# A change to a kernel

A Trainium2 kernel in raw Bass. Each change is traced through the code before it is run; then its result is given, and at the end why.

## The inputs

From the reference program:

~~~python
kernel_name = 'mk_adaln_d2_jaxref_r8_193ed4'
~~~

The reference program's inputs, by name, type and shape:

~~~text
L0_attn_x: float32 [4, 1024, 128]
L0_attn_Wk: float32 [128, 128]
L0_attn_bk: float32 [128]
L0_attn_Wv: float32 [128, 512]
L0_attn_bv: float32 [512]
L0_attn_Wf: float32 [512, 128]
L0_attn_bf: float32 [128]
L0_ffn_router_w: float32 [8, 128]
L0_ffn_router_bias: float32 [8]
L0_ffn_sw1: float32 [128, 256]
L0_ffn_sw3: float32 [128, 256]
L0_ffn_sw2: float32 [256, 128]
L0_ffn_ew1: float32 [8, 128, 128]
L0_ffn_ew2: float32 [8, 128, 128]
L0_c: float32 [4, 128]
L0_wmod: float32 [128, 768]
L1_attn_qkv_w: float32 [384, 128]
L1_attn_proj_w: float32 [128, 128]
L1_attn_proj_b: float32 [128]
L1_attn_curvature: float32 [1, 4, 1, 1]
L1_ffn_router_w: float32 [16, 128]
L1_ffn_bias: float32 [16]
L1_ffn_gate_w: float32 [16, 128, 128]
L1_ffn_up_w: float32 [16, 128, 128]
L1_ffn_down_w: float32 [16, 128, 128]
L1_ffn_sh_gate_w: float32 [128, 256]
L1_ffn_sh_up_w: float32 [128, 256]
L1_ffn_sh_down_w: float32 [256, 128]
L1_c: float32 [4, 128]
L1_wmod: float32 [128, 768]
~~~

## The kernel

This version passes the check below. Parts that the changes do not touch are left out, as marked.

~~~python
from contextlib import ExitStack
import numpy as np
import concourse.bass as bass
from concourse import mybir
P = 128
B, N, D = 4, 1024, 128
NT = N // P
CH = 512
NC = N // CH
HEADS, HD = 16, 8
UNITS = HEADS // 4
SLOTS = 3
# ... lines 13 to 17 left out
LN_EPS = 1e-5
MASK = -1e38
ARG_GAP = float(np.float32(1.0 + 1e-07) - np.float32(1.0))
HYP_EPS = 1e-06
NORM_EPS = 1e-24
HYP_UNIT = 3
LOW, HIGH = -3e38, 3e38
# ... lines 25 to 27 left out
STEPS = []
# ... lines 29 to 33 left out
PIECES = []
# ... lines 35 to 81 left out
OUTS = [output_order(l) for l in range(2)]
def side_plan(l, more):
# ... lines 84 to 127 left out
    for p in sorted(plan):
        items = []
        for kind, what in plan[p]:
            on_pe = kind not in ("maxima", "maxima1", "maxima2", "stats0", "norm0")
            items.append((kind, n if on_pe else None, what))
# ... lines 133 to 141 left out
class Guest:
    def __init__(self, parts):
        self.parts = parts
        self.place = next(parts, None)
    def until(self, place):
# ... lines 147 to 152 stand in the diff
class Ffn:
    def __init__(self, name, experts, gated):
        self.name, self.experts, self.gated = name, experts, gated
        self.work = [("shared", f, c) for f in range(2) for c in range(NC)]
        self.work += [("expert", e, c) for c in range(NC) for e in range(experts)]
        self.first = [2 * NC + experts * c for c in range(NC)]
        self.last = [2 * NC + experts * (c + 1) - 1 for c in range(NC)]
# ... lines 160 to 165 stand in the diff
            return ctx.enter_context(nc.sbuf_tensor(name, shape, dt))
        def sem(name):
            s = ctx.enter_context(nc.semaphore(name))
            loop_sems.append(s)
            return s
# ... lines 171 to 180 stand in the diff
            return a.rearrange("e p m -> p e m")
        weight("wk", [P, D], ins["Wk"])
        weight("wv", [P, 512], ins["Wv"])
        weight("wf", [P, 4, D], blocks(ins["Wf"]))
        weight("q", [P, D], ins["wq"])
        weight("qs", [P, D], ins["wqs"])
        weight("k", [P, D], ins["wk1"])
        weight("ks", [P, D], ins["wks"])
        weight("v", [P, D], ins["wv1"])
        weight("proj", [P, D], ins["proj"])
        for l, p in ((0, "L0"), (1, "L1")):
            e = FFN[l].experts
            weight(f"router{l}", [P, e], ins[p + "_router"])
            weight(f"rbias{l}", [P, e], ins[p + "_rbias"].rearrange("(a e) -> a e", a=1).broadcast_to([P, e]))
            weight(f"shg{l}", [P, 256], ins[p + "_shg"])
            weight(f"shu{l}", [P, 256], ins[p + "_shu"])
            weight(f"shd{l}", [P, 2, D], blocks(ins[p + "_shd"]))
            weight(f"gate{l}", [P, e, P], experts(ins[p + "_gate"]))
# ... lines 199 to 209 left out
        cols = w["cols"]
        C_BK, C_BF, C_PB, C_QS, C_COS, C_BV = 0, 1, 2, 4, 5, 8
        identb = sb("identb", [P, P], BF16)
        maskqk = sb("maskqk", [P, P], BF16)
        ones32 = sb("ones32", [P, 32])
        consts = sb("consts", [P, 8])
        mod = sb("mod", [P, 2, 6, B])
        hyp = sb("hyp", [P, 8])
        curvb = sb("curvb", [P, 4])
        xTs = sb("xT", [P, 2, N])
        hTs = sb("hT", [P, 2, N])
        xin = sb("xin", [P, NT, D])
        xn = sb("xn", [P, NT, D])
        kT = sb("kT", [P, N])
        st = sb("st", [P, NT, 6])
        mv = sb("mv", [P, NT, 2])
        sd = sb("sd", [P, 2, NT])
        qop = sb("qop", [P, SLOTS, 4, N], BF16)
        kop = sb("kop", [P, SLOTS, 4, N], BF16)
        vt = sb("vt", [P, NT, HEADS * 32])
        pr = sb("pr", [P, 3, 4, CH])
# ... lines 231 to 235 left out
        nm = sb("nm", [P, 2, 32])
        nr = sb("nr", [P, 3, 32])
        nmp = sb("nmp", [P, 96], BF16)
# ... lines 239 to 245 stand in the diff
        gb = wb[:, 1]
        parts = wb[:].rearrange("p a b c -> p (a b c)").bitcast(BF16)[:, 0:6 * N].rearrange(
            "p (s i n) -> p s i n", s=2, i=3)
        parts0 = on[:, 1:4, :].rearrange("p a n -> p (a n)").bitcast(BF16).rearrange("p (s i n) -> p s i n", s=2, i=3)
        tmp = xn[:].rearrange("p t d -> p (t d)")
        kin = xin[:].rearrange("p t d -> p (t d)")
        F = [wb[:, 1, 2:4].rearrange("p a n -> p (a n)"), on[:, 2, :]]
        squares = [rsb[:], pr[:, 0, 0:2]]
        cmpa = pr[:, 0].rearrange("p a b -> p (a b)")
        def xT(b):
            return xTs[:, b % 2, :]
        def hT(b):
            return hTs[:, b % 2, :]
        def hyp_x(k):
            c, _, q0, wd, _ = STEPS[k // 2]
            return wb[:, 0, 2 * (k % 2):2 * (k % 2) + 2, q0 - c * CH:q0 - c * CH + wd]
        def hyp_z(b, k):
            c, _, q0, wd, _ = STEPS[k // 2]
            z = (hT(b).rearrange("p (j n) -> p j n", j=2), tmp.rearrange("p (j n) -> p j n", j=2), rsb[:],
                 wb[:, 1, 0:2], wb[:, 1, 2:4])[k % HYP_RING]
            return z[:, :, q0 - c * CH:q0 - c * CH + wd]
        fa, fh = pr[:, 1, 0:3], pr[:, 2, 0:3]
        ft = (on[:, 0, 0:CH], on[:, 0, CH:2 * CH], pr[:, 1, 3])
# ... lines 269 to 273 left out
        def gb_count(l, b, n):
            return 16 * ((n + (0 if l or not b else FFN[1].experts * NC)) // 4 + 1)
        hmax_dram = nc.dram_tensor("hmax_scratch", [NC, 4, N], F32, kind="Internal").ap()
# ... lines 277 to 356 stand in the diff
        ln_std = [sem(f"ln{n}_std") for n in range(4)]
        ln_norm = [sem(f"ln{n}_norm") for n in range(4)]
        ln_back = [None] + [sem(f"ln{n}_back") for n in range(1, 4)]
        h_ready = [None] + [sem(f"h{n}_ready") for n in range(1, 4)]
        ln_eps = sem('ln_eps')
        dve_chain, act_chain = sem("dve_chain"), sem("act_chain")
        class Attn:
            def __init__(self, l):
                n = f"a{l}_"
                if l:
                    self.proj, self.proj_used = sem(n + "proj"), sem(n + "proj_used")
# ... lines 368 to 386 left out
        at = [Attn(0), Attn(1)]
# ... lines 388 to 414 left out
        def chunk(t, c):
            return t[:, c * CH:(c + 1) * CH]
        def tensor_program(pe, b):
            def turn_tiles(src, bank, done, first=None):
                for t in range(NT):
                    if first:
                        first(t)
                    mm = pe.transpose(ps[:, bank + t // 4, (t % 4) * P:(t % 4 + 1) * P], src(t), w["ident"][:])
                    if t % 4 == 3:
                        mm.then_inc(done, 1)
            def layer_norm(n, b):
                turn_tiles(lambda t: xT(b)[:, t * P:(t + 1) * P], 0, ln_tok[n],
                           (lambda t: pe.wait_ge(x_for[n], t // 4 + 1)) if n < 3 else None)
                turn_tiles(lambda t: xn[:, t, :], 2, ln_back[n],
                           lambda t: pe.wait_ge(ln_norm[n], t + 1))
            def project(wt, c, bank, done):
                pe.matmul(ps[:, bank, :], wt, chunk(hT(b), c), start=True, stop=True).then_inc(done, 1)
            def attention(l):
                a = at[l]
                more = b > 0 if l == 0 else b + 1 < B
                def count(kind, what):
                    return side_count(l, more, kind, what)
# ... lines 437 to 445 stand in the diff
                        n0, n1 = (("q", "qs"), ("k", "ks"))[i]
                        if i:
                            pe.wait_ge(a.proj_used, c + 1)
                        else:
                            pe.wait_ge(h_ready[2], c + 1)
                        project(w[n0][:], c, 4 + c, a.proj)
                        project(w[n1][:], c, 6 + c, a.proj)
# ... lines 453 to 491 left out
                def side_job(kind, g, what):
# ... lines 493 to 499 left out
                    if kind == "piece":
                        u, j, p = what
                        qb, k0, wd, _ = PIECES[p]
# ... lines 503 to 669 left out
                if l:
                    turns = [count("turn", (i, u, c)) for i, (_, u, c) in enumerate(OUTS[l])]
                    for t in range(NT):
                        pe.wait_ge(a.side_out, max(n for n, x in zip(turns, OUTS[l]) if x[2] == t // 4))
                        mm = pe.transpose(ps[:, t // 4, (t % 4) * P:(t % 4 + 1) * P], kT[:, t * P:(t + 1) * P],
                                          w["ident"][:])
                        if t % 4 == 3:
                            mm.then_inc(y_turn, 1)
                    for c in range(NC):
                        pe.wait_ge(y_T, c + 1)
                        pe.matmul(ps[:, 2 + c, :], w["proj"][:], chunk(hT(b), c), start=True,
# ... lines 681 to 686 stand in the diff
                            mm = pe.matmul(ps[:, c, :], w["wf"][:, u, :], on[:, u, c * CH:(c + 1) * CH],
                                           start=u == 0, stop=u == UNITS - 1)
                        mm.then_inc(a.final, 1)
            def ffn(l, b, guest):
                f, g = FFN[l], fs[l]
                E, R = f.experts, len(f.gate_banks)
                for t in range(NT):
                    pe.wait_ge(h_ready[2 * l + 1], t // 4 + 1)
                    mm = pe.matmul(ps[:, 7, t * E:(t + 1) * E], hT(b)[:, t * P:(t + 1) * P], w[f"router{l}"][:],
                                   start=True, stop=True)
                mm.then_inc(g.logits, 1)
                def gates(c):
                    pe.wait_ge(g.parts, c + 1)
                    for t in range(4):
                        mm = pe.transpose(ps[0:E, 7, t * P:(t + 1) * P], lg[:, 3, 4 * c + t, 0:E], w["ident"][:])
# ... lines 702 to 753 left out
        def scalar_program(act, b):
            chain = [0]
            def exp_tables():
                nc.scalar.preload_act_table_set("natural_log_exp_and_others")
            def link(i):
                chain[0] += 1
                i.then_inc(act_chain, 1)
                act.wait_ge(act_chain, chain[0])
            def layer_norm(n, b):
                l, j = n // 2, 3 * (n % 2)
                exp_tables()
                for c in range(NC):
                    act.wait_ge(ln_back[n], c + 1)
                    nc.scalar.activation(chunk(hT(b), c), ps[:, 2 + c, :], ACT.Identity,
                                         scale=mod[:, l, j + 1, b:b + 1],
                                         bias=mod[:, l, j, b:b + 1]).then_inc(h_ready[n], 1)
            def values_out():
                a = at[0]
# ... lines 772 to 778 stand in the diff
                    act.wait_ge(norm_ready, 2 * i + c + 1)
                    nc.scalar.activation(squares[i][:, c, :], chunk((on[:, 0, :], kT[:])[i], c),
                                         ACT.Square).then_inc(sq_ready, 1)
                def factor(i, c):
                    n = 2 * i + c
                    r = chunk(F[i], c)
                    act.wait_ge(ss_ready, n + 1)
                    nc.scalar.activation(r, ps[:, (6 if i else 0) + c, :], ACT.Relu,
                                         bias=consts[:, 5:6]).then_inc(ss_cl, 1)
                    act.wait_ge(ss_cl, n + 1)
                    link(nc.scalar.activation(r, r, ACT.Ln, bias=consts[:, 4:5]))
                    nc.scalar.activation(r, r, ACT.Exp, scale=consts[:, 6:7]).then_inc(factors, 1)
# ... lines 791 to 798 left out
                nc.scalar.copy(tA, ps[:, 2, 0:64]).then_inc(t_col, 1)
# ... lines 800 to 802 left out
                nc.scalar.activation(tR, tR, ACT.Exp, scale=-0.5).then_inc(t_inv, 1)
                act.wait_ge(v_ones, 1)
                for c in range(NC):
                    act.wait_ge(a.vps, c + 1)
                    for t in range(4):
                        ins_ = nc.scalar.copy(vt[:, 4 * c + t, :].rearrange("p (h e) -> p h e", e=32)[:, :, 0:HD],
                                              ps[:, 4 + c, t * P:(t + 1) * P].rearrange("p (h e) -> p h e", e=HD))
                    ins_.then_inc(a.v, 1)
                act.wait_ge(t_ps, 1)
                nc.scalar.copy(trow[0].rearrange("p (a b) -> p a b", a=2), ps[0:36, 2:4, :]).then_inc(t_row, 1)
                act.wait_ge(t_ps, 2)
                act.wait_ge(scaled, 2)
                nc.scalar.copy(trow[1].rearrange("p (a b) -> p a b", a=2), ps[0:36, 6:8, :]).then_inc(t_krow, 1)
            def attention(l):
# ... lines 817 to 820 left out
                def std0(c):
                    y = sd[:, 0, 4 * c:4 * c + 4]
                    act.wait_ge(ln_var[0], c + 1)
                    link(nc.scalar.activation(y, mv[:, 4 * c:4 * c + 4, 1], ACT.Ln, bias=consts[:, 0:1]))
                    nc.scalar.activation(y, y, ACT.Exp, scale=-0.5).then_inc(ln_std[0], 1)
                def sums_out(u, c):
# ... lines 827 to 830 left out
                    nc.scalar.activation(rsb[:, i % 2, :], ps[:, 5, :], ACT.Ln).then_inc(a.s_out, 1)
                    act.wait_ge(a.s_out, i + 1)
                    nc.scalar.activation(rsb[:, i % 2, :], rsb[:, i % 2, :], ACT.Exp, scale=-1.0).then_inc(a.rs, 1)
                def hyp_max_root(c):
# ... lines 835 to 837 left out
                    nc.scalar.activation(z, z, ACT.Exp, scale=0.5).then_inc(hyp_s, 1)
                def hyp_max(c):
# ... lines 840 to 842 left out
                    for j in range(4):
                        ins_ = nc.scalar.activation(z[:, j], z[:, j], ACT.Ln, scale=hyp[:, 4 + j:5 + j],
                                                    bias=consts[:, 2:3])
                    link(ins_)
                    nc.scalar.activation(z, z, ACT.Exp, scale=-1.0).then_inc(hyp_s, 1)
                def hyp_root(k):
# ... lines 849 to 851 left out
                    nc.scalar.activation(z, z, ACT.Exp, scale=0.5).then_inc(h_root, 1)
                def hyp_log(k):
                    z = hyp_z(b, k)
                    act.wait_ge(h_sum, k + 1)
                    nc.scalar.activation(z, z, ACT.Ln, bias=consts[:, 1:2]).then_inc(h_log, 1)
                def hyp_score(k):
# ... lines 858 to 860 left out
                    nc.scalar.activation(z, z, ACT.Exp, scale=-1.0).then_inc(h_score, 1)
# ... lines 862 to 865 left out
                def std_exp(g):
                    u, s = divmod(g, NS)
                    c, kb, q0, wd, _ = STEPS[s]
# ... lines 869 to 905 left out
                if l == 0:
                    sums_out(UNITS - 1, 1)
                    for c in range(NC):
                        for u in range(UNITS):
                            act.wait_ge(a.on, NC * u + c + 1)
                            nc.scalar.activation(chunk(on[:, u, :], c), chunk(on[:, u, :], c), ACT.Gelu,
                                                 bias=cols[:, C_BV + u:C_BV + u + 1]).then_inc(a.gelu, 1)
# ... lines 913 to 951 left out
        def vector_program(dve, b):
            chain = [0]
            def link(i):
                chain[0] += 1
                i.then_inc(dve_chain, 1)
                dve.wait_ge(dve_chain, chain[0])
# ... lines 958 to 965 left out
            def layer_norm(n):
                def tile(t):
                    return ps[:, t // 4, (t % 4) * P:(t % 4 + 1) * P]
                for c in range(NC):
                    dve.wait_ge(ln_tok[n], c + 1)
                    for t in range(4 * c, 4 * c + 4):
                        ins_ = nc.vector.bn_stats(st[:, t, :], tile(t))
                    link(ins_)
                    for t in range(4 * c, 4 * c + 4):
                        ins_ = nc.vector.bn_aggr(mv[:, t, :], st[:, t, :])
# ... lines 976 to 995 left out
            def prepare():
# ... lines 997 to 1000 left out
                for i in range(2):
                    for c in range(NC):
                        dve.wait_ge(a.proj, 4 * i + 2 * c + 2)
                        nc.vector.tensor_tensor(chunk(dsts[i], c), ps[:, 4 + c, :], chunk(cos, c), ALU.mult)
                        ins_ = nc.vector.tensor_tensor(chunk(tmp, c), ps[:, 6 + c, :], chunk(sin, c), ALU.mult)
# ... lines 1006 to 1009 left out
                for i in range(2):
                    dve.wait_ge(factors, 2 * i + 2)
                    if i == 0:
                        ins_ = nc.vector.scalar_tensor_tensor(out=q0, in0=q0, scalar=cols[:, C_QS:C_QS + 1], in1=F[0],
# ... lines 1014 to 1019 left out
            def attention(l):
# ... lines 1021 to 1066 left out
                def side_job(kind, g, what):
# ... lines 1068 to 1096 left out
                    if kind == "piece":
                        u, j, p = what
                        qb, k0, wd, col = PIECES[p]
                        ins_ = nc.vector.tensor_reduce(mx[:, nth(l, u) % 2, j, qb, col % 2:col % 2 + 1],
                                                       ps[:, bank, 0:wd], AX.X, ALU.max, negate=True)
                    elif kind == "max":
                        u, chunks = what
                        i = MAXES[l].index(what)
                        if is_hyp(l, u):
                            if chunks[0]:
                                dve.wait_ge(hm_stored, 16)
                            ins_ = nc.vector.tensor_copy(hrow[:], ps[0:32, bank, 0:P])
                        else:
                            if i and not is_hyp(l, MAXES[l][i - 1][0]):
                                dve.wait_ge(a.maxrow[MAXES[l][i - 1][0]], 48)
                            ins_ = nc.vector.tensor_copy(mrow[:], ps[0:96, bank, 0:P])
# ... lines 1113 to 1117 left out
                    elif kind == "xT":
                        ins_ = nc.vector.tensor_copy(chunk(xT(b + 1), what[0]), ps[:, bank, :])
                    elif kind == "hT":
                        ins_ = nc.vector.tensor_scalar(chunk(hT(b + 1), what[0]), ps[:, bank, :],
                                                       mod[:, 0, 1, b + 1:b + 2], mod[:, 0, 0, b + 1:b + 2],
                                                       ALU.mult, ALU.add)
                    elif kind == "kp":
                        ins_ = nc.vector.tensor_scalar(chunk(kin, what[0]), ps[:, bank, :], cols[:, C_BK:C_BK + 1],
                                                       None, ALU.add)
                    else:
# ... lines 1128 to 1133 left out
                        for j in range(4):
                            ins_ = nc.vector.tensor_tensor(y[:, 4 * c:4 * c + 4, u, j, :], o[:, :, j, 0:HD],
                                                           rec[:, :, j:j + 1].broadcast_to([P, 4, HD]), ALU.mult)
                    ins_.then_inc(a.side_out, 1)
                def outputs_out(i):
                    _, u, c = OUTS[l][i]
# ... lines 1140 to 1149 left out
                def hyp_arg(k):
                    c, kb, q0, wd, _ = STEPS[k // 2]
# ... lines 1152 to 1163 left out
                def hyp_shift(k):
                    c, kb, q0, wd, _ = STEPS[k // 2]
# ... lines 1166 to 1219 left out
                link(nc.vector.tensor_tensor(dst, dst, w["after"][:, 16 - E:16].unsqueeze(1).broadcast_to([P, T, E]),
                                             ALU.add))
                link(nc.vector.tensor_scalar(dst, dst, k - 0.5, None, ALU.is_lt))
            def route(l, c, stage):
# ... lines 1224 to 1258 left out
                elif stage == 2 and l:
                    for t in range(T):
                        ins_ = nc.vector.max(best[:, t], vals[:, t])
                    link(ins_)
                    link(nc.vector.memset(best[:, :, 4:8], LOW))
                    for t in range(T):
                        ins_ = nc.vector.match_replace(marked[:, t], best[:, t], vals[:, t], HIGH)
# ... lines 1266 to 1285 left out
            def ffn(l, b, guest):
                f, g = FFN[l], fs[l]
                def update(c):
                    dve.wait_ge(g.down, f.last[c] + 1)
                    nc.vector.scalar_tensor_tensor(out=chunk(xT(b), c), in0=ps[:, c, :], scalar=mod[:, l, 5, b:b + 1],
                                                   in1=chunk(xT(b), c), op0=ALU.mult, op1=ALU.add).then_inc(g.x, 1)
# ... lines 1292 to 1320 left out
            first = Guest(attention(0)) if b < B else nobody
            if b:
                layer_norm(3)
                first.until(-2)
                ffn(1, b - 1, first)
# ... lines 1326 to 1331 stand in the diff
                Guest(attention(1)).until(LAST + 1)
                return
            for c in range(NC):
                dve.wait_ge(s_out_tok, c + 1)
                nc.vector.tensor_copy(xn[:, 4 * c:4 * c + 4, :].rearrange("p t d -> p (t d)"),
                                      ps[:, 2 + c, :]).then_inc(x_out, 1)
        def pool_program(pool, b):
            chain = [0]
# ... lines 1340 to 1355 left out
            def cut(l, g):
                c, kb, q0, wd, diag = STEPS[g % NS]
                if diag:
                    past = pr[:, g % 3, :, q0 - c * CH:q0 - c * CH + P]
                    pool.wait_ge(at[l].exps, 2 * (g + 1))
                    nc.gpsimd.affine_select(past, past, [[0, 4], [1, P]], ALU.is_ge, 0.0, base=0,
                                            channel_multiplier=-1).then_inc(at[l].cut, 1)
# ... lines 1363 to 1368 left out
            def scale_out(u, c):
                i = NC * u + c
                pool.wait_ge(at[0].o_out, i + 1)
                pool.wait_ge(at[0].rs, i + 1)
                nc.gpsimd.tensor_tensor(on[:, u, c * CH:(c + 1) * CH], osb[:, i % 2, :], rsb[:, i % 2, :],
                                        ALU.mult).then_inc(at[0].on, 1)
            def rstd(n):
                for c in range(NC):
                    pool.wait_ge(ln_var[n], c + 1)
                    v = sd[:, 0, 4 * c:4 * c + 4]
                    nc.gpsimd.tensor_scalar(v, mv[:, 4 * c:4 * c + 4, 1], LN_EPS, None, ALU.add).then_inc(ln_eps, 1)
                    chain[0] += 1
                    pool.wait_ge(ln_eps, chain[0])
                    nc.gpsimd.tensor_tensor(sd[:, 1, 4 * c:4 * c + 4], v, consts[:, 3:4].broadcast_to([P, 4]),
                                            ALU.pow).then_inc(ln_std[n], 1)
            def geometry():
                done = [0]
                def link(i):
                    done[0] += 1
                    i.then_inc(t_chain, 1)
                    pool.wait_ge(t_chain, done[0])
                pool.wait_ge(t_col, 1)
                nc.gpsimd.tensor_tensor(tA.rearrange("p (n h) -> p n h", h=4), tA.rearrange("p (n h) -> p n h", h=4),
                                        hyp[:, 0:4].unsqueeze(1).broadcast_to([P, 16, 4]), ALU.add).then_inc(t_sum, 1)
# ... lines 1393 to 1404 left out
                src, r = by_tile(tT), by_tile(tU)
# ... lines 1406 to 1410 left out
                for i in range(3):
                    nc.gpsimd.tensor_copy(q9[:, :, i], tp[:, :, 0])
                    ins_ = nc.gpsimd.tensor_copy(k9[:, :, i], tp[:, :, 1, i].unsqueeze(2).broadcast_to([P, NT, 3, 4]))
# ... lines 1414 to 1448 left out
        def sync_program(sp, b):
            def load_rows(l, u, side, i):
                heads = slice(4 * u, 4 * u + 4)
                if side:
                    src = kparts[l, :, :, heads, :].rearrange("i d h n -> (i d) (h n)").unsqueeze(1)
                    sp.dma_start(kop[0:PAIRS, slot(l, u), :, :].rearrange("p h n -> p (h n)"),
                                 src.broadcast_to([3 * HD, 3, 4 * N])).then_inc(at[l].ops[u], 16)
                else:
                    src = qparts[l, :, :, heads, :].rearrange("d i h n -> (d i) (h n)")
                    sp.dma_start(qop[24 * i:24 * i + 24, slot(l, u), :, :].rearrange("p h n -> p (h n)"),
                                 src).then_inc(at[l].ops[u], 16)
# ... lines 1460 to 1463 left out
            def store_heads(l, side, i, heads):
                dst = kparts[l, i] if side else qparts[l, :, i]
                return sp.dma_start(dst[:, heads].rearrange("d h n -> h d n"),
                                    parts[HD * heads.start:HD * heads.stop, side, i])
            def store_hyp(side):
                for i in range(3):
                    sp.wait_ge(at[1].parts, 3 * side + i + 1)
                    store_heads(1, side, i, slice(12, 16)).then_inc(hyp_stored[side], 16)
            def load_geometry():
                for op, rows, ready in ((qop, trow[0], t_row), (kop, trow[1], t_krow)):
                    sp.wait_ge(ready, 1)
                    sp.dma_start(op[TROW:TROW + 9, slot(1, HYP_UNIT), :, :], rows).then_inc(at[1].ops[HYP_UNIT], 16)
            def store_parts(l, side, first, p):
                for i in range(3):
                    sp.wait_ge(at[l].parts, first + i + 1)
                    dst = kparts[l, i] if side else qparts[l, :, i]
                    sp.dma_start(dst.rearrange("d h n -> h d n"), p[:, i]).then_inc(at[l].stored[side], 16)
            def gate_rows(l, guest):
                f, g = FFN[l], fs[l]
                guest.until(-2)
                for c in range(NC):
# ... lines 1485 to 1487 left out
                    for e in range(f.experts):
# ... lines 1489 to 1491 left out
                        sp.dma_start(gb[:, n % 4, :], gates_dram[l, c, e:e + 1, :].broadcast_to([P, CH])).then_inc(
                            gb_in[n % 4], 16)
                        guest.until(n)
            def operands0():
# ... lines 1496 to 1499 left out
                sp.wait_ge(at[0].stored[1], 48)
                load_rows(0, 0, 1, 0)
                yield 5
                sp.wait_ge(at[0].stored[0], 48)
# ... lines 1504 to 1508 left out
                if b + 1 < B:
                    sp.dma_start(xin[:], ins["x"][b + 1].rearrange("(t p) d -> p t d", p=P)).then_inc(x_in, 16)
            def send_maxima(l, more, u, chunks):
                sp.wait_ge(at[l].side_out, side_count(l, more, "max", (u, chunks)))
                for i in range(3):
                    r = MAXROW + i
                    sp.dma_start(qop[r:r + 1, slot(l, u), :, :].rearrange("p j (q n) -> p (j q) n", n=P),
                                 mrow[32 * i:32 * i + 32, :]).then_inc(at[l].maxrow[u], 16)
            def store_out():
                for c in range(NC):
                    sp.wait_ge(at[0].side_out, side_count(0, True, "out", (c,)))
                    sp.dma_start(out[b - 1, c * CH:(c + 1) * CH, :].rearrange("(t p) d -> p t d", p=P),
                                 xn[:, 4 * c:4 * c + 4, :]).then_inc(x_done, 16)
            def spread_hyp_maxima(c):
                sp.wait_ge(at[1].side_out, side_count(1, b + 1 < B, "max", (HYP_UNIT, (c,))))
# ... lines 1524 to 1526 left out
                sp.dma_start(nbc[:, :, c * CH:(c + 1) * CH], rows.broadcast_to([P, 4, CH])).then_inc(hm_in[c], 16)
            nobody = Guest(iter(()))
            if b == B:
# ... lines 1530 to 1533 left out
                                 xn[:, 4 * c:4 * c + 4, :]).then_inc(x_done, 16)
                sp.wait_ge(x_done, 32)
                return
            first = Guest(operands0())
# ... lines 1538 to 1543 stand in the diff
            send_maxima(0, b > 0, 1, BOTH)
            sp.wait_ge(at[0].pv, NS)
            load_unit(0, 3)
            for u in (2, 3):
                send_maxima(0, b > 0, u, BOTH)
            sp.wait_ge(at[0].x, NC)
            sp.dma_start(cos, ins["cos"]).then_inc(tables, 16)
            sp.dma_start(qop[MAXROW:MAXROW + 3, slot(1, HYP_UNIT), :, :], ins["onerow"]).then_inc(
                at[1].ops[HYP_UNIT], 16)
            sp.dma_start(sin, ins["sin"]).then_inc(tables, 16)
# ... lines 1554 to 1562 left out
            for side in range(2):
                for i in range(3):
                    store_heads(1, side, i, slice(0, 12)).then_inc(at[1].stored[side], 16)
            for u in (0, 1):
                for side in range(2):
                    if u == 0:
                        sp.wait_ge(at[1].stored[side], 48)
# ... lines 1570 to 1573 left out
            send_maxima(1, b + 1 < B, 1, BOTH)
            sp.wait_ge(at[1].pv, NS)
            load_unit(1, 2)
            send_maxima(1, b + 1 < B, 2, BOTH)
            if b:
                sp.wait_ge(x_done, 32)
        first_sem, last_sem = loop_sems[0].num, loop_sems[-1].num
# ... lines 1581 to 1596 stand in the diff
                    if t % 4 == 3:
                        mm.then_inc(ln_back[1], 1)
                for c in range(NC):
# ... lines 1600 to 1620 stand in the diff
                def link(i):
# ... lines 1622 to 1627 stand in the diff
                link(ins_)
                for t in range(NT):
                    ins_ = nc.vector.bn_aggr(mv[:, t, :], st[:, t, :])
                ins_.then_inc(ln_var[0], 1)
                y, z, v = sd[:, 0, :], sd[:, 1, :], mv[:, :, 1]
                dve.wait_ge(ln_std[0], 1)
                link(nc.vector.tensor_tensor(z, y, y, ALU.mult))
                link(nc.vector.scalar_tensor_tensor(out=z, in0=v, scalar=LN_EPS, in1=z, op0=ALU.add, op1=ALU.mult))
                link(nc.vector.tensor_scalar(z, z, -0.5, 1.5, ALU.mult, ALU.add))
                link(nc.vector.tensor_tensor(z, z, y, ALU.mult))
                dve.wait_ge(ln_tok[1], 1)
# ... lines 1639 to 1646 stand in the diff
                @block.sync
                def _(sp):
                    sync_program(sp, b)
                @block.tensor
                def _(pe):
                    tensor_program(pe, b)
                @block.scalar
                def _(act):
                    scalar_program(act, b)
                @block.vector
                def _(dve):
                    vector_program(dve, b)
                @block.gpsimd
                def _(pool):
                    pool_program(pool, b)
            next_batch()
def kernel(**inputs):
# ... lines 1664 to 1674 left out
    cols = np.zeros((P, 16), np.float32)
# ... lines 1676 to 1679 left out
    curv = a["L1_attn_curvature"].reshape(-1)
    cols[:, 0], cols[:, 1], cols[:, 2] = a["L0_attn_bk"], a["L0_attn_bf"], a["L1_attn_proj_b"]
    cols[:, 4] = 1.0 / np.sqrt(HD)
    cols[cosine, 4] = np.sqrt(HD)
    cols[hyper, 4] = np.repeat(curv, HD)
# ... lines 1685 to 1718 left out
    ins = {n: nc.dram_tensor("in_" + n, v.shape, mybir.dt.from_np(v.dtype), kind="ExternalInput").ap()
# ... lines 1720 to 1724 left out
~~~

## The check

Each version is built for the chip and then run in the instruction-level simulator with its race detector on. The run must end, and the outputs must be finite and agree with the reference within bounds. A version can fail by a data race, a semaphore race, a deadlock, NaN or inf, wrong values, a read of memory that it has not written, or a refusal by the build. The simulator fills memory that was never written with NaN and refuses most reads of bytes that still belong to an earlier tile.

## Change 1, to the kernel above

~~~diff
--- before.py
+++ after.py
@@ -147,6 +147,10 @@
         while self.place is not None and self.place <= place:
             self.place = next(self.parts, None)
 V_FROM, PIECES_FROM, LOADS_FROM, LAST = 0, 9, 6, 99
+def v_banks(b):
+    return 1 if b else 2
+def v_bank(b, t):
+    return 6 if b else 4 + t % 2
 def piece_place(n):
     return PIECES_FROM + n // 2
 MAXIMA_AT = piece_place(4 * NP_ - 1) + 2
@@ -160,6 +164,7 @@
         self.gates_at = [self.first[0] - 1, self.first[0] + 6]
         self.gate_banks = (2, 3) if gated else (2, 3, 6)
 FFN = [Ffn("f0", 8, False), Ffn("f1", 16, True)]
+FIRST_WEIGHTS = ("ident", "c", "cols", "maskt", "wk", "wv")
 def adaln_kernel(nc, ins, out):
     with ExitStack() as ctx:
         def sb(name, shape, dt=F32):
@@ -171,10 +176,10 @@
         loop_sems = []
         ps = ctx.enter_context(nc.psum_tensor("ps", [P, 8, CH], F32))
         w = {}
-        setup_loads = []
+        first_loads, late_loads = [], []
         def weight(name, shape, src, dt=F32):
             w[name] = sb("w_" + name, shape, dt)
-            setup_loads.append((w[name][:], src))
+            (first_loads if name in FIRST_WEIGHTS else late_loads).append((w[name][:], src))
         def blocks(a):
             return a.rearrange("(k p) m -> p k m", p=P)
         def experts(a):
@@ -239,7 +244,7 @@
         mrow = sb("mrow", [96, P], BF16)
         hrow = sb("hrow", [32, P])
         rec = sb("rec", [P, 4, 4])
-        wmod = pr[:].rearrange("p a b c -> p (a b c)")[:, 0:6 * D]
+        wmod = [pr[:].rearrange("p a b c -> p (a b c)")[:, 6 * D * l:6 * D * (l + 1)] for l in range(2)]
         cos, sin = on[:, 1, :], on[:, 2, :]
         lg = osb[:].rearrange("p a b -> p (a b)").rearrange("p (i t e) -> p i t e", i=8, t=NT)
         gT = rsb[0:16]
@@ -277,80 +282,9 @@
         gates_dram = nc.dram_tensor("gates_scratch", [2, NC, 16, CH], F32, kind="Internal").ap()
         qparts = nc.dram_tensor("qparts_scratch", [2, HD, 3, HEADS, N], BF16, kind="Internal").ap()
         kparts = nc.dram_tensor("kparts_scratch", [2, 3, HD, HEADS, N], BF16, kind="Internal").ap()
-        s_load = ctx.enter_context(nc.semaphore("s_load"))
-        s_small = ctx.enter_context(nc.semaphore("s_small"))
-        s_silu = ctx.enter_context(nc.semaphore("s_silu"))
-        s_mm = ctx.enter_context(nc.semaphore("s_mm"))
-        s_modc = ctx.enter_context(nc.semaphore("s_modc"))
-        s_wmod = ctx.enter_context(nc.semaphore("s_wmod"))
-        s_sdve = ctx.enter_context(nc.semaphore("s_sdve"))
-        with nc.Block() as block:
-            @block.sync
-            def _(sp):
-                for dst, src in setup_loads:
-                    sp.dma_start(dst, src).then_inc(s_load, 16)
-                sp.dma_start(curvb[:], ins["curv"].rearrange("(a e) -> a e", a=1).broadcast_to([P, 4])).then_inc(
-                    s_small, 16)
-                for l, name in ((0, "L0_wmod"), (1, "L1_wmod")):
-                    if l:
-                        sp.wait_ge(s_mm, 2)
-                    sp.dma_start(wmod, ins[name]).then_inc(s_wmod, 16)
-            @block.gpsimd
-            def _(pool):
-                nc.gpsimd.memset(ones32[:], 1.0)
-                nc.gpsimd.memset(kop[:], 1.0)
-                nc.gpsimd.memset(consts[:, 0:1], LN_EPS)
-                nc.gpsimd.memset(consts[:, 2:3], HYP_EPS)
-                nc.gpsimd.memset(nm[:], 0.0)
-                nc.gpsimd.memset(consts[:, 1:2], 1.0)
-                nc.gpsimd.memset(consts[:, 3:4], -0.5)
-                nc.gpsimd.memset(consts[:, 4:5], NORM_EPS)
-                nc.gpsimd.memset(consts[:, 5:6], -NORM_EPS)
-            @block.scalar
-            def _(act):
-                act.wait_ge(s_load, 16 * len(setup_loads))
-                nc.scalar.activation(w["c"][:], w["c"][:], ACT.Silu).then_inc(s_silu, 1)
-                act.wait_ge(s_sdve, 1)
-                nc.scalar.activation(hyp[:, 4:8], hyp[:, 0:4], ACT.Sqrt)
-            @block.tensor
-            def _(pe):
-                pe.wait_ge(s_silu, 1)
-                pe.wait_ge(s_load, 16 * len(setup_loads))
-                pe.transpose(ps[:, 7, 0:P], w["maskt"][:], w["ident"][:]).then_inc(s_mm, 1)
-                for l in range(2):
-                    pe.wait_ge(s_wmod, 16 * (l + 1))
-                    for j in range(6):
-                        mm = pe.matmul(ps[:, l, B * j:B * j + B], wmod[:, j * D:(j + 1) * D],
-                                       w["c"][:, l * B:(l + 1) * B], start=True, stop=True)
-                    mm.then_inc(s_mm, 1)
-            @block.vector
-            def _(dve):
-                chain = [0]
-                def link(i):
-                    chain[0] += 1
-                    i.then_inc(s_modc, 1)
-                    dve.wait_ge(s_modc, chain[0])
-                dve.wait_ge(s_load, 16 * len(setup_loads))
-                nc.vector.tensor_copy(identb[:], w["ident"][:])
-                nc.vector.tensor_scalar(consts[:, 6:7], cols[:, C_COS:C_COS + 1], -0.5, None, ALU.mult)
-                dve.wait_ge(s_small, 16)
-                nc.vector.reciprocal(hyp[:, 0:4], curvb[:]).then_inc(s_sdve, 1)
-                dve.wait_ge(s_mm, 1)
-                nc.vector.tensor_copy(maskqk[:], ps[:, 7, 0:P])
-                for l in range(2):
-                    dve.wait_ge(s_mm, l + 2)
-                    m = mod[:, l].rearrange("p j b -> p (j b)")
-                    link(nc.vector.tensor_copy(m, ps[:, l, 0:6 * B]))
-                    for j in (1, 4):
-                        link(nc.vector.tensor_scalar(mod[:, l, j], mod[:, l, j], 1.0, None, ALU.add))
-                    for j in (2, 5):
-                        g = mod[:, l, j]
-                        link(nc.vector.tensor_scalar(nr[:, 0, 0:B], g, 0.0, 2.0, ALU.is_ge, ALU.mult))
-                        link(nc.vector.tensor_scalar(nr[:, 1, 0:B], nr[:, 0, 0:B], -1.0, None, ALU.add))
-                        link(nc.vector.tensor_scalar(nr[:, 2, 0:B], g, -1.0, None, ALU.mult))
-                        link(nc.vector.tensor_tensor(nr[:, 0, 0:B], nr[:, 2, 0:B], g, ALU.max))
-                        link(nc.vector.scalar_tensor_tensor(out=g, in0=nr[:, 0, 0:B], scalar=0.25,
-                                                            in1=nr[:, 1, 0:B], op0=ALU.max, op1=ALU.mult))
+        s_first = ctx.enter_context(nc.semaphore("s_first"))
+        s_late = ctx.enter_context(nc.semaphore("s_late"))
+        firsts, late = 16 * (len(first_loads) + 1), 16 * len(late_loads)
         x_in, x_out, x_done, s_out_tok = sem("x_in"), sem("x_out"), sem("x_done"), sem("s_out_tok")
         ln_tok = [None] + [sem(f"ln{n}_tok") for n in range(1, 4)]
         ln_var = [sem(f"ln{n}_var") for n in range(4)]
@@ -437,9 +371,9 @@
                 def values_projection():
                     for t in range(NT):
                         yield V_FROM + t
-                        if t:
-                            pe.wait_ge(a.v, t)
-                        pe.matmul(ps[:, 6, :], hT(b)[:, t * P:(t + 1) * P], w["wv"][:],
+                        if t >= v_banks(b):
+                            pe.wait_ge(a.v, t - v_banks(b) + 1)
+                        pe.matmul(ps[:, v_bank(b, t), :], hT(b)[:, t * P:(t + 1) * P], w["wv"][:],
                                   start=True, stop=True).then_inc(a.vps, 1)
                 if l:
                     def rotated(i, c):
@@ -681,6 +615,8 @@
                                   stop=True).then_inc(a.final, 1)
                 else:
                     pe.wait_ge(a.exps, 2 * NS * UNITS)
+                    if b == 0:
+                        pe.wait_ge(s_late, late)
                     for c in range(NC):
                         for u in range(UNITS):
                             pe.wait_ge(a.gelu, UNITS * c + u + 1)
@@ -772,7 +708,7 @@
                 for t in range(NT):
                     yield V_FROM + t + 1
                     act.wait_ge(a.vps, t + 1)
-                    nc.scalar.copy(vt[:, t, :], ps[:, 6, :]).then_inc(a.v, 1)
+                    nc.scalar.copy(vt[:, t, :], ps[:, v_bank(b, t), :]).then_inc(a.v, 1)
             def prepare():
                 a = at[1]
                 def square(i, c):
@@ -1326,6 +1262,8 @@
             first.until(LAST + 1)
             if b < B:
                 layer_norm(1)
+                if b == 0:
+                    dve.wait_ge(s_late, late)
                 ffn(0, b, nobody)
                 layer_norm(2)
                 prepare()
@@ -1538,6 +1476,9 @@
             if b:
                 gate_rows(1, first)
             first.until(LAST)
+            if b == 0:
+                for dst, src in late_loads:
+                    sp.dma_start(dst, src).then_inc(s_late, 16)
             send_maxima(0, b > 0, 0, BOTH)
             if b:
                 store_out()
@@ -1581,16 +1522,68 @@
         assert last_sem - first_sem + 1 == len(loop_sems)
         def next_batch():
             nc.all_engine_barrier(sems_to_clear=range(first_sem, last_sem + 1))
+        s_mod = ctx.enter_context(nc.semaphore("s_mod"))
+        s_silu = ctx.enter_context(nc.semaphore("s_silu"))
+        s_mm = ctx.enter_context(nc.semaphore("s_mm"))
+        s_ready = ctx.enter_context(nc.semaphore("s_ready"))
+        s_consts = ctx.enter_context(nc.semaphore("s_consts"))
         with nc.Block() as block:
             @block.sync
             def _(sp):
                 sp.dma_start(xin[:], ins["x"][0].rearrange("(t p) d -> p t d", p=P)).then_inc(x_in, 16)
+                sp.dma_start(curvb[:], ins["curv"].rearrange("(a e) -> a e", a=1).broadcast_to([P, 4])).then_inc(
+                    s_first, 16)
+                for dst, src in first_loads:
+                    sp.dma_start(dst, src).then_inc(s_first, 16)
+                for l, name in ((0, "L0_wmod"), (1, "L1_wmod")):
+                    sp.dma_start(wmod[l], ins[name]).then_inc(s_mod, 16)
+            @block.gpsimd
+            def _(pool):
+                nc.gpsimd.memset(consts[:, 0:1], LN_EPS)
+                nc.gpsimd.memset(consts[:, 2:3], HYP_EPS)
+                nc.gpsimd.memset(consts[:, 1:2], 1.0)
+                nc.gpsimd.memset(consts[:, 3:4], -0.5)
+                nc.gpsimd.memset(consts[:, 4:5], NORM_EPS)
+                nc.gpsimd.memset(consts[:, 5:6], -NORM_EPS).then_inc(s_consts, 1)
+                nc.gpsimd.memset(nm[:], 0.0)
+                nc.gpsimd.memset(ones32[:], 1.0)
+                nc.gpsimd.memset(kop[:], 1.0)
+            @block.scalar
+            def _(act):
+                act.wait_ge(s_ready, 1)
+                nc.scalar.activation(hyp[:, 4:8], hyp[:, 0:4], ACT.Sqrt)
+                act.wait_ge(s_first, firsts)
+                nc.scalar.activation(w["c"][:], w["c"][:], ACT.Silu).then_inc(s_silu, 1)
+                nc.scalar.preload_act_table_set("natural_log_exp_and_others")
+                y = sd[:, 0, :]
+                act.wait_ge(s_consts, 1)
+                act.wait_ge(ln_var[0], 1)
+                nc.scalar.activation(y, mv[:, :, 1], ACT.Ln, bias=consts[:, 0:1]).then_inc(act_chain, 1)
+                act.wait_ge(act_chain, 1)
+                nc.scalar.activation(y, y, ACT.Exp, scale=-0.5).then_inc(ln_std[0], 1)
+                act.wait_ge(s_ready, 2)
+                for c in range(NC):
+                    act.wait_ge(ln_back[1], c + 1)
+                    nc.scalar.activation(chunk(hT(0), c), ps[:, 2 + c, :], ACT.Identity, scale=mod[:, 0, 1, 0:1],
+                                         bias=mod[:, 0, 0, 0:1]).then_inc(h_ready[1], 1)
+                for c in range(NC):
+                    act.wait_ge(at[1].proj, c + 1)
+                    nc.scalar.activation(chunk(kin, c), ps[:, 4 + c, :], ACT.Identity, bias=cols[:, C_BK:C_BK + 1])
             @block.tensor
             def _(pe):
+                pe.wait_ge(s_first, firsts)
                 pe.wait_ge(x_in, 16)
                 for t in range(NT):
                     mm = pe.transpose(ps[:, t // 4, (t % 4) * P:(t % 4 + 1) * P], xin[:, t, :], w["ident"][:])
                 mm.then_inc(ln_tok[1], 1)
+                pe.transpose(ps[:, 7, 0:P], w["maskt"][:], w["ident"][:]).then_inc(s_mm, 1)
+                pe.wait_ge(s_silu, 1)
+                pe.wait_ge(s_mod, 32)
+                for l in range(2):
+                    for j in range(6):
+                        mm = pe.matmul(ps[:, 6, 32 * l + B * j:32 * l + B * j + B], wmod[l][:, j * D:(j + 1) * D],
+                                       w["c"][:, l * B:(l + 1) * B], start=True, stop=True)
+                    mm.then_inc(s_mm, 1)
                 for t in range(NT):
                     pe.wait_ge(ln_norm[0], t + 1)
                     mm = pe.transpose(ps[:, 2 + t // 4, (t % 4) * P:(t % 4 + 1) * P], xin[:, t, :], w["ident"][:])
@@ -1600,21 +1593,6 @@
                     pe.wait_ge(h_ready[1], c + 1)
                     pe.matmul(ps[:, 4 + c, :], w["wk"][:], chunk(hT(0), c), start=True, stop=True).then_inc(
                         at[1].proj, 1)
-            @block.scalar
-            def _(act):
-                nc.scalar.preload_act_table_set("natural_log_exp_and_others")
-                y = sd[:, 0, :]
-                act.wait_ge(ln_var[0], 1)
-                nc.scalar.activation(y, mv[:, :, 1], ACT.Ln, bias=consts[:, 0:1]).then_inc(act_chain, 1)
-                act.wait_ge(act_chain, 1)
-                nc.scalar.activation(y, y, ACT.Exp, scale=-0.5).then_inc(ln_std[0], 1)
-                for c in range(NC):
-                    act.wait_ge(ln_back[1], c + 1)
-                    nc.scalar.activation(chunk(hT(0), c), ps[:, 2 + c, :], ACT.Identity, scale=mod[:, 0, 1, 0:1],
-                                         bias=mod[:, 0, 0, 0:1]).then_inc(h_ready[1], 1)
-                for c in range(NC):
-                    act.wait_ge(at[1].proj, c + 1)
-                    nc.scalar.activation(chunk(kin, c), ps[:, 4 + c, :], ACT.Identity, bias=cols[:, C_BK:C_BK + 1])
             @block.vector
             def _(dve):
                 chain = [0]
@@ -1622,6 +1600,26 @@
                     chain[0] += 1
                     i.then_inc(dve_chain, 1)
                     dve.wait_ge(dve_chain, chain[0])
+                def modulation(l):
+                    dve.wait_ge(s_mm, l + 2)
+                    m = mod[:, l].rearrange("p j b -> p (j b)")
+                    link(nc.vector.tensor_copy(m, ps[:, 6, 32 * l:32 * l + 6 * B]))
+                    for j in (1, 4):
+                        ins_ = nc.vector.tensor_scalar(mod[:, l, j], mod[:, l, j], 1.0, None, ALU.add)
+                    ins_.then_inc(s_ready, 1)
+                def gate_sign(l):
+                    for j in (2, 5):
+                        g = mod[:, l, j]
+                        link(nc.vector.tensor_scalar(nr[:, 0, 0:B], g, 0.0, 2.0, ALU.is_ge, ALU.mult))
+                        link(nc.vector.tensor_scalar(nr[:, 1, 0:B], nr[:, 0, 0:B], -1.0, None, ALU.add))
+                        link(nc.vector.tensor_scalar(nr[:, 2, 0:B], g, -1.0, None, ALU.mult))
+                        link(nc.vector.tensor_tensor(nr[:, 0, 0:B], nr[:, 2, 0:B], g, ALU.max))
+                        link(nc.vector.scalar_tensor_tensor(out=g, in0=nr[:, 0, 0:B], scalar=0.25,
+                                                               in1=nr[:, 1, 0:B], op0=ALU.max, op1=ALU.mult))
+                dve.wait_ge(s_first, firsts)
+                nc.vector.reciprocal(hyp[:, 0:4], curvb[:]).then_inc(s_ready, 1)
+                nc.vector.tensor_scalar(consts[:, 6:7], cols[:, C_COS:C_COS + 1], -0.5, None, ALU.mult)
+                nc.vector.tensor_copy(identb[:], w["ident"][:])
                 dve.wait_ge(x_in, 16)
                 for t in range(NT):
                     ins_ = nc.vector.bn_stats(st[:, t, :], xin[:, t, :])
@@ -1639,8 +1637,14 @@
                 for t in range(NT):
                     nc.vector.tensor_scalar(xin[:, t, :], xin[:, t, :], mv[:, t, 0:1], sd[:, 1, t:t + 1],
                                             ALU.subtract, ALU.mult).then_inc(ln_norm[0], 1)
+                modulation(0)
+                dve.wait_ge(s_mm, 1)
+                nc.vector.tensor_copy(maskqk[:], ps[:, 7, 0:P])
                 for c in range(NC):
                     nc.vector.tensor_copy(chunk(xT(0), c), ps[:, c, :])
+                gate_sign(0)
+                modulation(1)
+                gate_sign(1)
         next_batch()
         for b in range(B + 1):
             with nc.Block() as block:
~~~

### Trace

1. Hunks, in order.
 - `v_banks`, `v_bank`: value-projection bank is 6 for b>0, and 4 + t%2 for b=0.
 - `FIRST_WEIGHTS`, `first_loads`/`late_loads`: the load list is split.
 - `wmod`: now two 768-float slices of `pr`.
 - Old setup block and its seven semaphores removed; `s_first`, `s_late`, `firsts`, `late` added.
 - `values_projection` and the scalar copy into `vt` use the new bank function.
 - PE waits `s_late` before `w["wf"]`; DVE waits it before `ffn(0, b, nobody)`.
 - Sync issues the late loads after `first.until(LAST)` when b is 0.
 - One merged block: new `s_mod`, `s_silu`, `s_mm`, `s_ready`, `s_consts`; modulation matmuls go to bank 6 columns 32*l, mask transpose to bank 7.
 - DVE gains `modulation` and `gate_sign`, and four former setup instructions.

2. Values, b=0. PE: `if t >= v_banks(b): pe.wait_ge(a.v, t - v_banks(b) + 1)`.
 - t=0 uses bank 4 and t=1 uses bank 5, both without a wait. t=2 uses bank 4 and waits `a.v` ≥ 1, which is the copy of t=0 out of bank 4. t=7 uses bank 5 and waits 6, the copy of t=5.
 - ACT copies from `v_bank(b, t)` after `a.vps` ≥ t+1. For b>0 the wait is `a.v` ≥ t, as before.
 - The pair is consistent. Other users of banks 4 and 5 during these places (part of the side-job and step code) lie in omitted lines. The earlier `kin` reads of banks 4 and 5 in setup are behind `next_batch()`.

3. Load split. The first set is six weights, plus curvature: `firsts` = 16*7 = 112.
 - Sync issues seven DMAs that increment `s_first`, and every waiter asks for the full 112, so no partial count can be taken as completion.
 - `s_mod` has two DMAs and one wait at 32, also the full sum.
 - The Trainium skill's DMA page warns about partial sums on a shared semaphore; neither wait is partial.

4. Late weights. Who reads them first?
 - PE reads `w["wf"]` after `pe.wait_ge(s_late, late)`, and everything PE does later (`router0`, q, k, experts) follows that wait on its queue.
 - DVE reads `rbias` and `after` in route code, after its own wait before `ffn(0, b, nobody)`.
 - Apart from `wf`, the printed parts of attention(0) use `wv` and `cols`, both from the first set. Any late weight in an omitted side job cannot be seen.
 - Could sync fail to reach the late loads? They follow `first.until(LAST)` and wait on nothing from PE's final projection, so no cycle appears. `s_late` is outside `loop_sems`, so no barrier clears it.

5. `wmod` space. `pr` has 3*4*512 = 6144 floats per partition; the slices are 0:768 and 768:1536. Nothing else in the merged block touches `pr`. Removing the wait for `s_mm` 2 is right, because the second load no longer overwrites the first. This closes.

6. Merged block, ACT against DVE and Pool.
 - `hyp[:, 4:8]` is read-dependent on the reciprocal, which increments `s_ready` to 1; ACT waits 1.
 - `consts[:, 0:1]` is written by Pool; the sixth memset increments `s_consts`, and ACT waits it before the Ln. Each Q7 core works through its queue in order, so the earlier memsets are done.
 - `consts[:, 6:7]` is not read in this block.
 - ACT Identity reads `mod[:, 0, 0:2, 0:1]` after `s_ready` 2, which comes from the second `tensor_scalar` of `modulation(0)`. The plain copy is linked. Later `gate_sign` writes columns j = 2 and 5, and `modulation(1)` writes l = 1; those bytes differ from ACT's.

7. Deadlock check on the merged queues.
 - ACT order: `s_ready` 1, `s_first`, Silu, `ln_var[0]`, Exp, `s_ready` 2, `ln_back`.
 - PE order: token transposes with `ln_tok[1]`, mask transpose, `s_silu`, `s_mod`, modulation matmuls, then `ln_norm`.
 - DVE order: `s_first`, bn_stats, `ln_std[0]`, `ln_tok[1]`, normalisation, `s_mm` 2, `s_mm` 1, copies, `s_mm` 3.
 - Each awaited increment sits before any wait that depends on it. No cycle.

8. `xin` hazards. DVE overwrites `xin` only after `ln_tok[1]`, so the PE reads are complete. ACT writes `kin` (the same bytes) after `at[1].proj`, issued behind the second transposes on PE; matmuls complete in program order per the TensorE page. This closes.

9. PSUM bank 6. The old code wrote layer l to `ps[:, l, B * j:B * j + B]`, one bank per layer. The new line is `ps[:, 6, 32 * l + B * j:32 * l + B * j + B]`.
 - l=0 writes columns 0..23, last matmul takes `s_mm` to 2. l=1 writes columns 32..55, `s_mm` to 3.
 - Nothing on PE stands between the two groups: PE has no wait on DVE there.
 - Values: `start=True` for l=1 clears only bits, not the data of l=0, and nothing accumulates, so numbers would be intact by that rule.

10. Who reads bank 6 and when? `modulation(0)` does `dve.wait_ge(s_mm, 2)` and then `tensor_copy(m, ps[:, 6, 0:24])`.
 - At `s_mm` = 2 the six matmuls of l=1 may be still to run, writing the same bank on all 128 partitions.
 - Does another wait order them? Before this point DVE has waited on `s_first`, `x_in`, `ln_std[0]` and `ln_tok[1]`. `ln_tok[1]` is issued before the modulation matmuls, and `ln_std[0]` comes from ACT after Silu; none follows an l=1 matmul.
 - The wait for `s_mm` 3 comes only in `modulation(1)`, after the read. In the other direction, PE's next DVE-dependent wait is `ln_norm[0]`, after the l=1 group.
 - So a DVE read and PE writes of one bank and the same quadrants are unordered. The PSUM page of the Trainium skill states that this pair collides even at disjoint columns, and says to guard by bank and quadrant, not by address.

11. Could timing keep them apart? DVE arrives after eight normalisations and PE after two `wmod` DMAs; either may be later. If PE is the later one, DVE is parked on `s_mm` 2 and reads just as the l=1 matmuls issue, an actual overlap. Only if DVE is later is the overlap avoided, and even then no semaphore states it.

12. Remaining places. Bank 7: PE writes the mask once, and DVE reads after `s_mm` ≥ 1. Banks 0 and 1: written before `ln_tok[1]`, copied later, not rewritten in this block. Banks 2 to 5 are read by ACT behind per-bank increments. `nr` is used by DVE alone through links.

13. Weighing. Space, semaphore totals, deadlock and first-write checks close on the printed lines. The one open access is step 10: the copy out of bank 6 in `modulation(0)` against the l=1 matmuls into bank 6, byte-disjoint yet in one bank. It is met in the setup block before any batch. The doubt is whether the detector judges by bank or by bytes and actual timing. The forecast is a PSUM bank conflict.

Verdict before the run: it fails with a data race (chance of passing: 33 in 100).

### Result

The version failed with a data race.

~~~text
PsumBankConflict: PSUM bank conflict (core 0): DVE READ(ps) and the earlier PE WRITE(ps) both use PSUM bank 6, partitions 0-31, and nothing orders them: the earlier instruction is PE instruction #21 and engine DVE is only synchronized with PE instructions through #15.
Prior Instruction I-120 :  PE Matmult out=[dt.float32@ps_set+3124:[[4096, 128], [1, 4]]] in=[dt.float32@w_c_set+4:[[8, 128], [1, 4]], dt.float32@pr_set+1408:[[6144, 128], [1, 128]]] start_tensor_calc=True stop_tensor_calc=True tile_size=(128, 128) tile_position=(0, 0)  update:S[s_mm]++1
Current Instruction I-184 : DVE TensorCopy wait:S[s_mm]>=2 out=[dt.float32@mod_set:[[48, 128], [1, 24]]] in=[dt.float32@ps_set+3072:[[4096, 128], [1, 24]]]  update:S[dve_chain]++1
~~~

## Trying a fix

Step 10 found this fault. DVE's copy of bank 6 columns 0..23 (element 3072) waits only for `s_mm` 2, while the PE matmul at element 3124, column 52, belongs to layer 1. Both layers share bank 6, so each copy needs `s_mm` 3.

~~~diff
--- before.py
+++ after.py
@@ -1602,5 +1602,5 @@
                     dve.wait_ge(dve_chain, chain[0])
                 def modulation(l):
-                    dve.wait_ge(s_mm, l + 2)
+                    dve.wait_ge(s_mm, 3)
                     m = mod[:, l].rearrange("p j b -> p (j b)")
                     link(nc.vector.tensor_copy(m, ps[:, 6, 32 * l:32 * l + 6 * B]))
~~~

With `s_mm` 3, every modulation matmul precedes both DVE copies, and PE does not write bank 6 again in this block. The third increment needs only `s_silu` and `s_mod` 32, neither of which needs a later DVE instruction, so no cycle arises. The remaining risk is a second fault in left-out attention lines, where banks 4 and 5 now carry the first values or a late weight is read. Chance of passing: 77 in 100.

The patched version passed the check.

The run confirms that waiting for `s_mm` 3 removes the conflict and that no second fault shows in the simulator; the patched version was not run on a chip. The patch cures the fault. It gives up the possible overlap of layer 0's copy with the layer 1 matmuls, and keeps the rest of the change. The forecast's risk in attention rested on left-out lines. The third increment also stands behind PE's waits for `s_first` and `x_in`, which DMAs alone raise, so there is still no cycle.

## Why change 1 failed

The deciding rule, in the message and on the PSUM page of the Trainium skill, goes by bank and partitions, not by bytes: a VectorE read must be ordered against every TensorE write to its bank and quadrants, disjoint columns included. In the kernel before the change the layers went to `ps[:, l, ...]`, banks 0 and 1, so a wait for one layer's group was enough.

By the PSUM page, a TensorE write and a VectorE read that overlap in time in one bank and quadrant collide on the chip even at disjoint columns, with error 1004 and mostly wrong read data; not run there.

The trace in hindsight. The forecast was right. Step 10 decided it, and it holds: it set the `s_mm` 2 wait against the l=1 matmuls and found no other wait that orders them. Step 13's doubt, "whether the detector judges by bank or by bytes and actual timing", is settled: the read and the write share no bytes, and the message complains of the bank and of missing order. The overlap in time in step 11 stays open: the message reports missing order, not timing. Steps 2 and 4 rested partly on left-out lines, for the other users of banks 4 and 5 and for late weights in side jobs; the patched version keeps those parts and passes in the simulator.

To carry over. When a change packs results of successive matmul groups into one PSUM bank, check that a VectorE or ScalarE read released after the first group is also ordered against the later groups' writes to that bank and its partitions, even where the columns are disjoint.
